# A change to a kernel

A Trainium2 kernel in Tile for eight cores. Each change is traced through the code before it is run; then its result is given, and at the end why.

## The inputs

From the reference program:

~~~python
kernel_name = 'mk_audio_tower_d1_tok_audfeat2048_r4_b63ad5'
~~~

The reference program's inputs, by name, type and shape, before any split over the cores:

~~~text
x: bfloat16 [128, 375, 64]
L0_tok_W: bfloat16 [1024, 512]
L0_tok_b: bfloat16 [512]
L0_tok_g1: bfloat16 [1024]
L0_tok_b1: bfloat16 [1024]
L0_tok_g2: bfloat16 [512]
L0_tok_b2: bfloat16 [512]
L0_attn_Wq: bfloat16 [512, 16, 128]
L0_attn_Wk: bfloat16 [512, 4, 128]
L0_attn_Wv: bfloat16 [512, 4, 128]
L0_attn_Wo: bfloat16 [2048, 512]
L0_ffn_gate_w: bfloat16 [512, 8]
L0_ffn_w1: bfloat16 [8, 512, 448]
L0_ffn_w2: bfloat16 [8, 448, 512]
L0_ffn_w3: bfloat16 [8, 512, 448]
L0_ffn_sw1: bfloat16 [512, 448]
L0_ffn_sw2: bfloat16 [448, 512]
L0_ffn_sw3: bfloat16 [512, 448]
L0_ffn_expert_bias: bfloat16 [8]
~~~

## The kernel

This version passes the check below.

~~~python
from concourse import mybir
import concourse.bass as bass
from concourse.masks import make_identity
from concourse.replica_groups import get_cc_xor_peer_info
F32 = mybir.dt.float32
F32R = mybir.dt.float32r
I32 = mybir.dt.int32
ET = mybir.EngineType
BF = mybir.dt.bfloat16
ACT = mybir.ActivationFunctionType
ALU = mybir.AluOpType
AX = mybir.AxisListType
NB = 16
NP = 23
NT = NB * NP
TS = [(0, 128), (128, 128), (256, 112)]
H, G, D = 16, 4, 128
E, HID = 8, 448
KB = 1024
EW = 3584 + 2048
def input_shard_spec():
    return {"x": (("core_a", "core_b", "hbm"), None, None)}
def kernel(tc, ins, outs):
    nc = tc.nc
    out = outs[0]
    x = ins["x"]
    with tc.sbuf_pool(name="wexp", bufs=1) as o1, tc.sbuf_pool(name="ovB", bufs=1) as ob, \
         tc.sbuf_pool(name="ovC", bufs=1) as oc, \
         tc.sbuf_pool(name="wts", bufs=1) as wp, tc.sbuf_pool(name="act", bufs=1) as ap, \
         tc.sbuf_pool(name="tmp", bufs=2) as tp:
        nc.scalar.preload_act_table_set("natural_log_exp_and_others")
        xt = [o1.tile([128, 1024], BF, name=f"xt{i}", offset=2 * KB * i) for i in range(3)]
        wtok = o1.tile([128, 8, 512], BF, name="wtok", offset=6 * KB)
        wr = o1.tile([128, 8, 512], F32R, name="wr", offset=14 * KB)
        xT = o1.tile([128, 8, NT], F32R, name="xT", offset=30 * KB)
        def load_x(q, i, row, b0, nb, p0, np_):
            src = x[b0:b0 + nb, p0 * 16:(p0 + np_) * 16, :].rearrange("b (p i) f -> b p (i f)", i=16)
            dst = xt[i][row:row + nb * np_, :]
            if nb == 1:
                q.dma_start(out=dst, in_=src[0])
            else:
                q.dma_start(out=dst.rearrange("(b p) f -> b p f", p=np_), in_=src)
        vecs = wp.tile([16, 128], BF, name="vecs")
        brow = wp.tile([1, 512], BF, name="brow")
        pieces = []
        for b in range(NB):
            t0 = b * NP
            while t0 < (b + 1) * NP:
                i = t0 // 128
                t1 = min((b + 1) * NP, (i + 1) * 128)
                pieces.append((i, t0 - i * 128, b, 1, t0 - b * NP, t1 - t0))
                t0 = t1
        nc.sync.dma_start(out=vecs[0:8, :], in_=ins["L0_tok_g1"].rearrange("(k p) -> k p", p=128))
        nc.scalar.dma_start(out=vecs[8:16, :], in_=ins["L0_tok_b1"].rearrange("(k p) -> k p", p=128))
        wsrc = ins["L0_tok_W"].rearrange("(k p) h -> p k h", p=128)
        qs = [nc.sync, nc.scalar]
        load_x(nc.sync, *pieces[0])
        load_x(nc.scalar, *pieces[1])
        for j in range(4):
            qs[j % 2].dma_start(out=wtok[:, 2 * j:2 * j + 2, :], in_=wsrc[:, 2 * j:2 * j + 2, :])
        for j, pc in enumerate(pieces[2:]):
            load_x((nc.sync, nc.gpsimd, nc.scalar, nc.gpsimd, nc.gpsimd)[j % 5], *pc)
        nc.scalar.dma_start(out=brow[:], in_=ins["L0_tok_b"].rearrange("(o h) -> o h", o=1))
        bc = o1.tile([128, 2, 512], BF, name="bc", offset=42 * KB)
        for j, nm in enumerate(["L0_tok_g2", "L0_tok_b2"]):
            nc.gpsimd.dma_start(out=bc[:, j, :], in_=ins[nm][:].partition_broadcast(128))
        ebias = wp.tile([128, 8], BF, name="ebias")
        nc.gpsimd.dma_start(out=ebias[:], in_=ins["L0_ffn_expert_bias"][:].partition_broadcast(128))
        wk = ob.tile([128, 4, 512], BF, name="wk", offset=0)
        nc.sync.dma_start(out=wk[:], in_=ins["L0_attn_Wk"].rearrange("(k p) h d -> p k (h d)", p=128))
        wv = ob.tile([128, 4, 512], BF, name="wv", offset=4 * KB)
        nc.sync.dma_start(out=wv[:], in_=ins["L0_attn_Wv"].rearrange("(k p) h d -> p k (h d)", p=128))
        wq = [oc.tile([128, 4, 512], BF, name=f"wq{g}", offset=4 * g * KB) for g in range(G)]
        qsrc = ins["L0_attn_Wq"].rearrange("(k p) h d -> p k (h d)", p=128)
        for g in range(G):
            nc.sync.dma_start(out=wq[g][:], in_=qsrc[:, :, g * 512:(g + 1) * 512])
        wo = [ob.tile([128, 4, 512], BF, name=f"wo{g}", offset=(8 + 4 * g) * KB) for g in range(G)]
        osrc = ins["L0_attn_Wo"].rearrange("(h p) c -> p h c", p=128)
        for g in range(G):
            nc.sync.dma_start(out=wo[g][:], in_=osrc[:, 4 * g:4 * g + 4, :])
        wg = wp.tile([128, 4, 8], BF, name="wg")
        nc.sync.dma_start(out=wg[:], in_=ins["L0_ffn_gate_w"].rearrange("(k p) e -> p k e", p=128))
        def load_ffn(t, s1, s3, s2):
            a = t[:, 0:3584].rearrange("p (k c) -> p k c", k=4)
            c = t[:, 3584:EW].rearrange("p (k c) -> p k c", k=4)
            s1 = s1.rearrange("(k p) h -> p k h", p=128)
            s3 = s3.rearrange("(k p) h -> p k h", p=128)
            nc.sync.dma_start(out=a[:, :, 0:384], in_=s1[:, :, 0:384])
            nc.sync.dma_start(out=a[:, :, 512:896], in_=s3[:, :, 0:384])
            nc.sync.dma_start(out=a[:, :, 384:448], in_=s3[:, :, 384:448])
            nc.sync.dma_start(out=a[:, :, 448:512], in_=s1[:, :, 384:448])
            nc.sync.dma_start(out=c[:, 0:3, :], in_=s2[0:384, :].rearrange("(k p) c -> p k c", p=128))
            nc.sync.dma_start(out=c[0:64, 3, :], in_=s2[384:448, :])
        wsh = wp.tile([128, EW], BF, name="wsh")
        load_ffn(wsh[:], ins["L0_ffn_sw1"], ins["L0_ffn_sw3"], ins["L0_ffn_sw2"])
        ident = wp.tile([128, 128], BF, name="ident")
        make_identity(nc, ident[:])
        identF = wp.tile([128, 128], F32, name="identF")
        nc.gpsimd.tensor_copy(identF[:], ident[:])
        ones = wp.tile([128, 128], BF, name="ones")
        nc.vector.memset(ones[:], 1.0)
        eps6 = wp.tile([128, 1], F32, name="eps6")
        nc.vector.memset(eps6[:], 1e-6)
        eps5 = wp.tile([128, 1], F32, name="eps5")
        nc.vector.memset(eps5[:], 1e-5)
        lnsc = wp.tile([128, 1], F32, name="lnsc")
        nc.vector.memset(lnsc[:], -0.5 * 4.852030263919617)
        iota8 = wp.tile([128, 3, 8], F32, name="iota8")
        nc.gpsimd.iota(iota8[:], pattern=[[0, 3], [1, 8]], base=0, channel_multiplier=0,
                       allow_small_or_imprecise_dtypes=True)
        wgr = wp.tile([128, 4, 8], F32R, name="wgr")
        tri = wp.tile([128, 128], BF, name="tri")
        nc.gpsimd.memset(tri[:], 1.0)
        nc.gpsimd.affine_select(tri[:], tri[:], pattern=[[1, 128]], compare_op=ALU.is_gt, fill=0.0, base=0,
                                channel_multiplier=-1)
        ones8 = wp.tile([128, 8], F32, name="ones8")
        nc.vector.memset(ones8[:], 1.0)
        slotid = wp.tile([128, 6], F32, name="slotid")
        nc.gpsimd.iota(slotid[:], pattern=[[128, 6]], base=0, channel_multiplier=1, allow_small_or_imprecise_dtypes=True)
        rsel = wp.tile([2, 2, 128], F32, name="rsel")
        nc.vector.tensor_copy(rsel[:], identF[0:2, 0:2].unsqueeze(2).to_broadcast([2, 2, 128]))
        def rstd_of(var, eps, P, nm):
            r = tp.tile([128, 1], F32, name="rs_" + nm, tag="rstd", bufs=6)
            nc.scalar.activation(r[:P], var, ACT.Ln, bias=eps[:P])
            nc.scalar.activation(r[:P], r[:P], ACT.Exp, scale=-0.5)
            return r
        def stats(src_chunks, P):
            nch = len(src_chunks)
            st = tp.tile([128, nch, 6], F32, name="st", tag=f"st{nch}", bufs=3)
            for j, s in enumerate(src_chunks):
                nc.vector.bn_stats(st[:P, j, :], s)
            mv = tp.tile([128, 2], F32, name="mv", tag="mv", bufs=6)
            nc.vector.bn_aggr(mv[:P], st[:P])
            return mv
        def neg_mean_rstd(mv, r, P):
            nb = tp.tile([128, 1], F32, name="nb", tag="nb", bufs=4)
            nc.vector.tensor_scalar(nb[:P], mv[:P, 0:1], r[:P], -1.0, ALU.mult, ALU.mult)
            return nb
        h1 = [ap.tile([128, 512], F32, name=f"h1_{i}") for i in range(3)]
        OC = 16 * KB
        xqT = oc.tile([128, 4, NT], BF, name="xqT", offset=OC)
        xqP = oc.tile([128, 4, NB, 32], BF, name="xqP", offset=OC + 3 * KB)
        kT = oc.tile([128, G, NT], BF, name="kT", offset=OC + 7 * KB)
        vt = oc.tile([128, 4, 512], BF, name="vt", offset=OC + 10 * KB)
        PB = 55 * KB
        oT = oc.tile([128, H, NT], BF, name="oT", offset=OC + 14 * KB)
        nc.gpsimd.memset(xqP[:], 0.0)
        gb = wp.tile([128, 16], F32, name="gb")
        gbr = wp.tile([128, 8, 2], F32R, name="gbr")
        pick1 = wp.tile([1, 2], BF, name="pick1")
        nc.vector.memset(pick1[:], 0.0)
        nc.vector.memset(pick1[:, 1:2], 1.0)
        cs = o1.tile([2, 512], F32R, name="cs", offset=47 * KB)
        with tc.psum_pool(name="ps1", bufs=1) as pp:
            pv_ = pp.tile([128, 16], BF, name="pvec", tag="sm", bufs=2)
            nc.tensor.transpose(pv_[:], vecs[:], ident[0:16, 0:16])
            nc.vector.tensor_copy(gb[:], pv_[:])
            nc.vector.tensor_copy(gbr[:], pv_[:].rearrange("p (t k) -> p k t", t=2))
            for k in range(8):
                if k % 2:
                    nc.scalar.copy(wr[:, k, :], wtok[:, k, :])
                else:
                    nc.vector.tensor_copy(wr[:, k, :], wtok[:, k, :])
            mx_, ep_ = [], []
            def emit_xt(i):
                t0, P = TS[i]
                for q in range(2):
                    ptr = pp.tile([128, 4, 128], BF, name="ptr", tag="tr", bufs=3)
                    for k in range(4):
                        nc.tensor.transpose(ptr[:, k, :P], xt[i][:P, (4 * q + k) * 128:(4 * q + k + 1) * 128], ident[:P, :P])
                    for k in range(4):
                        kk = 4 * q + k
                        if k % 2:
                            nc.scalar.activation(xT[:, kk, t0:t0 + P], ptr[:, k, :P], ACT.Copy, scale=gb[:, kk:kk + 1])
                        else:
                            nc.vector.tensor_scalar_mul(xT[:, kk, t0:t0 + P], ptr[:, k, :P], gb[:, kk:kk + 1])
            def emit_stats(i):
                t0, P = TS[i]
                mv = stats([xt[i][:P, 0:512], xt[i][:P, 512:1024]], P)
                ms = tp.tile([128, 2], F32, name="ms", tag="ms", bufs=3)
                nc.vector.tensor_scalar_mul(ms[:P, 0:1], mv[:P, 0:1], -1.0)
                nc.scalar.activation(ms[:P, 1:2], mv[:P, 1:2], ACT.Ln, bias=eps6[:P])
                nc.scalar.activation(ms[:P, 1:2], ms[:P, 1:2], ACT.Exp, scale=0.5)
                epb = tp.tile([128, 1], F32, name="epb", tag="epb", bufs=3)
                nc.vector.tensor_scalar(epb[:P], mv[:P, 1:2], 1e-6, 1e-6, ALU.add, ALU.mult)
                ep_.append(epb)
                pm = pp.tile([2, 128], F32, name="pm", tag="sm", bufs=2)
                nc.tensor.transpose(pm[:, :P], ms[:P, :], identF[:P, :P])
                al = tp.tile([2, 128], F32R, name="al", tag="al", bufs=3)
                nc.vector.tensor_copy(al[:, :P], pm[:, :P])
                mx_.append(al)
            emit_xt(0)
            emit_xt(1)
            emit_stats(0)
            emit_xt(2)
            emit_stats(1)
            emit_stats(2)
            pcs = pp.tile([2, 512], F32, name="pcs", tag="sm", bufs=2)
            pw = []
            for i, (t0, P) in enumerate(TS):
                ps = pp.tile([128, 512], F32, name="ps", tag="mm", bufs=3)
                for k in range(8):
                    if i == 0:
                        nc.tensor.matmul(pcs[:], gbr[:, k, :], wr[:, k, :], start=(k == 0), stop=False)
                    nc.tensor.matmul(ps[:P], xT[:, k, t0:t0 + P], wr[:, k, :], start=(k == 0), stop=False)
                    if i == 1 and k == 3:
                        nc.tensor.matmul(pw[0][:TS[0][1]], mx_[0][:, :TS[0][1]], cs[:], start=False, stop=True)
                if i == 0:
                    nc.tensor.matmul(pcs[:], pick1[:], brow[:], start=False, stop=True)
                    nc.scalar.copy(cs[:], pcs[:])
                else:
                    nc.tensor.matmul(ps[:P], mx_[i][:, :P], cs[:], start=False, stop=True)
                pw.append(ps)
            hs, rs, ms = [], [], []
            for i, (t0, P) in enumerate(TS):
                mv = stats([pw[i][:P]], P)
                r = tp.tile([128, 1], F32, name="rs_b", tag="rstd", bufs=6)
                nc.scalar.activation(r[:P], mv[:P, 1:2], ACT.Ln, bias=ep_[i][:P])
                nc.scalar.activation(r[:P], r[:P], ACT.Exp, scale=-0.5)
                hh = o1.tile([128, 512], F32, name=f"hh{i}", offset=(51 + 2 * i) * KB)
                nc.vector.scalar_tensor_tensor(hh[:P], pw[i][:P], mv[:P, 0:1], bc[:P, 0, :], ALU.subtract, ALU.mult)
                nc.vector.scalar_tensor_tensor(h1[i][:P], hh[:P], r[:P], bc[:P, 1, :], ALU.mult, ALU.add)
                mv = stats([h1[i][:P]], P)
                r = rstd_of(mv[:P, 1:2], eps5, P, "c")
                nb = neg_mean_rstd(mv, r, P)
                xq = o1.tile([128, 512], BF, name=f"xq{i}", offset=(57 + i) * KB)
                nc.scalar.activation(xq[:P], h1[i][:P], ACT.Identity, bias=nb[:P], scale=r[:P])
                pt2 = pp.tile([128, 4, 128], BF, name="pt2", tag="tr", bufs=3)
                for k in range(4):
                    nc.tensor.transpose(pt2[:, k, :P], xq[:P, k * 128:(k + 1) * 128], ident[:P, :P])
                nc.scalar.copy(xqT[:, :, t0:t0 + P], pt2[:, :, :P])
        h2 = h1
        xfT = oc.tile([128, 4, NT], BF, name="xfT", offset=0)
        xfB = oc.tile([128, 3, 512], BF, name="xfB", offset=9 * KB)
        xfR = oc.tile([128, 4, NT], F32R, name="xfR", offset=3 * KB)
        with tc.psum_pool(name="ps2", bufs=1) as pp:
            def mm_bank():
                return pp.tile([128, 512], F32, name="mmb", tag="mm", bufs=4)
            nc.vector.tensor_copy(xqP[:, :, :, 0:NP], xqT[:].rearrange("p k (b t) -> p k b t", t=NP))
            ks, pks_ = [], []
            for g in range(G):
                pk = mm_bank()
                pks_.append(pk)
                for k in range(4):
                    nc.tensor.matmul(pk[:, :256], wk[:, k, g * 128:(g + 1) * 128], xqT[:, k, :256],
                                     start=(k == 0), stop=(k == 3))
            for g in range(G):
                pk = pks_[g]
                for k in range(4):
                    nc.tensor.matmul(pk[:, 256:NT], wk[:, k, g * 128:(g + 1) * 128], xqT[:, k, 256:NT],
                                     start=(k == 0), stop=(k == 3))
                kr = o1.tile([128, NT], BF, name=f"kr{g}", offset=60 * KB + g * 736)
                nc.vector.tensor_copy(kr[:], pk[:, :NT])
                ksq = o1.tile([128, NT], BF, name=f"ksq{g}", offset=63 * KB + g * 736)
                nc.scalar.activation(ksq[:], pk[:, :NT], ACT.Square)
                ks.append((kr, ksq))
            prob = [o1.tile([92, NB, 32], BF, name=f"prob{g}", offset=PB + g * KB) for g in range(G)]
            for g in range(G):
                nc.gpsimd.memset(prob[g][:], 0.0)
            wx = {}
            def load_expert(e):
                wx[e] = o1.tile([128, EW], BF, name=f"wx{e}", offset=11 * e * KB)
                nc.gpsimd.memset(wx[e][64:128, EW - 512:EW], 0.0)
                load_ffn(wx[e][:], ins["L0_ffn_w1"][e], ins["L0_ffn_w3"][e], ins["L0_ffn_w2"][e])
            for e in (6, 7, 0, 1, 2, 3, 4):
                load_expert(e)
            def emit_k2(g):
                kr, ksq = ks[g]
                pks = pp.tile([128, 512], F32, name="pks", tag="S", bufs=1)
                nc.tensor.matmul(pks[:, :NT], ones[:], ksq[:], start=True, stop=True)
                rk = tp.tile([128, NT], F32, name="rk", tag="rk", bufs=2)
                nc.scalar.activation(rk[:], pks[:, :NT], ACT.Ln, bias=eps6[:], scale=1.0 / 128)
                nc.scalar.activation(rk[:], rk[:], ACT.Exp, scale=-0.5)
                nc.vector.tensor_mul(kT[:, g, :], kr[:], rk[:])
            def emit_v(bb):
                pvv = mm_bank()
                for k in range(4):
                    nc.tensor.matmul(pvv[:], xqP[:, k, 4 * bb:4 * bb + 4, :], wv[:, k, :], start=(k == 0), stop=(k == 3))
                nc.scalar.copy(vt[:, bb, :], pvv[:])
            st_ = {}
            def emit_q(g):
                qT = tp.tile([128, NB, 4, NP], BF, name="qT", tag="qT")
                qsq = tp.tile([128, NB, 4, NP], BF, name="qsq", tag="qsq")
                for hh_ in range(4):
                    pq = mm_bank()
                    for k in range(4):
                        nc.tensor.matmul(pq[:, :NT], wq[g][:, k, hh_ * 128:(hh_ + 1) * 128], xqT[:, k, :NT],
                                         start=(k == 0), stop=(k == 3))
                    pqv = pq[:, :NT].rearrange("p (b t) -> p b t", t=NP)
                    if hh_ % 2 == 0:
                        nc.vector.tensor_copy(qT[:, :, hh_, :], pqv)
                    else:
                        nc.scalar.copy(qT[:, :, hh_, :], pqv)
                nc.vector.tensor_mul(qsq[:], qT[:], qT[:])
                st_["q", g] = (qT, qsq)
            def emit_s(g):
                qT, qsq = st_["q", g]
                pS = pp.tile([92, 512], F32, name="pS", tag="S", bufs=1)
                S = pS[:, 0:NT].rearrange("p (b t) -> p b t", t=NP)
                pr = pS[:, NT:NT + NB]
                for b in range(NB):
                    nc.tensor.matmul(S[:, b, :], qT[:, b], kT[:, g, b * NP:(b + 1) * NP],
                                     start=True, stop=True)
                for b in range(NB):
                    nc.tensor.matmul(pr[:, b:b + 1], qsq[:, b], ones[:, 0:1], start=True, stop=True)
                rq = tp.tile([92, NB], F32, name="rq", tag="rq")
                nc.scalar.activation(rq[:], pr, ACT.Ln, bias=eps6[:92], scale=1.0 / 128)
                nc.scalar.activation(rq[:], rq[:], ACT.Exp, bias=lnsc[:92], scale=-0.5)
                mx = tp.tile([92, NB], F32, name="mx", tag="mx")
                nc.vector.reduce_max(mx[:], S, axis=AX.X)
                sc = tp.tile([92, NB, NP], F32, name="sc", tag="sc")
                nc.vector.tensor_sub(sc[:], S, mx[:].unsqueeze(2).to_broadcast([92, NB, NP]))
                nc.vector.tensor_mul(sc[:], sc[:], rq[:].unsqueeze(2).to_broadcast([92, NB, NP]))
                nc.scalar.activation(sc[:], sc[:], ACT.Exp)
                st_["s", g] = sc
            def emit_p(g):
                sc = st_["s", g]
                sm = tp.tile([92, NB], F32, name="sm", tag="sm")
                nc.vector.reduce_sum(sm[:], sc[:], axis=AX.X)
                nc.vector.reciprocal(sm[:], sm[:])
                nc.vector.tensor_mul(prob[g][:, :, 0:NP], sc[:], sm[:].unsqueeze(2).to_broadcast([92, NB, NP]))
            def emit_t(g):
                pT = pp.tile([128, 4, 92], BF, name="pT", tag="mm", bufs=4)
                for bb in range(4):
                    nc.tensor.transpose(pT[:, bb, :], prob[g][:, 4 * bb:4 * bb + 4, :], ident[:92, :92])
                PT = tp.tile([128, 4, 92], BF, name="PT", tag="PT")
                nc.vector.tensor_copy(PT[:], pT[:])
                st_["t", g] = PT
            def emit_pv(g):
                PT = st_["t", g]
                for j in range(4):
                    po = mm_bank()
                    for bb in range(4):
                        nc.tensor.matmul(po[:, bb * 92:(bb + 1) * 92],
                                         vt[32 * j:32 * j + NP, bb, g * 128:(g + 1) * 128],
                                         PT[32 * j:32 * j + NP, bb, :], start=True, stop=True)
                    dst = oT[:, 4 * g:4 * g + 4, :].rearrange("p h (bb j t) -> p j bb h t", j=4, t=NP)[:, j]
                    src = po[:, :NT].rearrange("p (bb h t) -> p bb h t", h=4, t=NP)
                    if j % 2:
                        nc.scalar.copy(dst, src)
                    else:
                        nc.vector.tensor_copy(dst, src)
            nc.gpsimd.memset(xfB[96:128, 2, :], 0.0)
            pso = [pp.tile([128, 512], F32, name=f"pso{i}", tag=f"wo{i}", bufs=1) for i in range(3)]
            def emit_wo(g, i):
                t0, P = TS[i]
                for h in range(4 * g, 4 * g + 4):
                    nc.tensor.matmul(pso[i][:P], oT[:, h, t0:t0 + P], wo[g][:, h % 4, :], start=(h == 0), stop=(h == H - 1))
            emit_k2(0)
            emit_q(0)
            emit_k2(1)
            emit_v(0)
            emit_v(1)
            emit_k2(2)
            emit_v(2)
            emit_v(3)
            emit_k2(3)
            emit_s(0)
            emit_q(1)
            emit_p(0)
            emit_s(1)
            emit_t(0)
            emit_q(2)
            emit_pv(0)
            emit_p(1)
            emit_s(2)
            emit_t(1)
            emit_q(3)
            emit_pv(1)
            emit_p(2)
            emit_s(3)
            emit_t(2)
            emit_wo(0, 0)
            emit_wo(1, 0)
            emit_pv(2)
            emit_p(3)
            emit_wo(0, 1)
            emit_wo(1, 1)
            emit_wo(2, 0)
            emit_t(3)
            emit_wo(2, 1)
            emit_pv(3)
            emit_wo(3, 0)
            emit_wo(3, 1)
            def emit_ln(i):
                t0, P = TS[i]
                nc.vector.tensor_add(h2[i][:P], pso[i][:P], h1[i][:P])
                mv = stats([h2[i][:P]], P)
                r = rstd_of(mv[:P, 1:2], eps5, P, "d")
                xf = tp.tile([128, 512], F32, name="xf", tag="hh", bufs=2)
                nc.vector.tensor_scalar(xf[:P], h2[i][:P], mv[:P, 0:1], r[:P], ALU.subtract, ALU.mult)
                nc.gpsimd.tensor_copy(xfB[:P, i, :], xf[:P])
                return xf
            def emit_xft(i, xf):
                t0, P = TS[i]
                pt2 = mm_bank()
                p4 = pt2[:].rearrange("p (k t) -> p k t", k=4)
                for k in range(4):
                    nc.tensor.transpose(p4[:, k, :P], xf[:P, k * 128:(k + 1) * 128], identF[:P, :P])
                nc.scalar.copy(xfR[:, :, t0:t0 + P], p4[:, :, :P])
                nc.vector.tensor_copy(xfT[:, :, t0:t0 + P], p4[:, :, :P])
            x0 = emit_ln(0)
            emit_wo(0, 2)
            emit_wo(1, 2)
            emit_wo(2, 2)
            x1 = emit_ln(1)
            emit_xft(0, x0)
            emit_wo(3, 2)
            emit_xft(1, x1)
            x2 = emit_ln(2)
            emit_xft(2, x2)
        load_expert(5)
        nc.vector.tensor_copy(wgr[:], wg[:])
        lg = ap.tile([128, 3, 8], F32, name="lg")
        nc.vector.memset(lg[:], 0.0)
        mine = oc.tile([128, 3, 512], BF, name="mine", offset=12 * KB)
        nc.gpsimd.memset(mine[96:128, 2, :], 0.0)
        every = ob.tile([128, 8, 3, 512], BF, name="every", offset=0)
        s12b = oc.tile([128, 2, NT], F32, name="s12b", offset=3 * KB)
        iota1 = oc.tile([128, NT], F32, name="iota1", offset=6 * KB)
        hS = oc.tile([128, 4, NT], BF, name="hS", offset=OC)
        slF = [oc.tile([128, 4, NT], BF, name=f"slF{i}", offset=OC + (3 + 3 * i) * KB) for i in range(2)]
        bbF = [oc.tile([128, 4, NT], BF, name=f"bbF{i}", offset=OC + (9 + 3 * i) * KB) for i in range(2)]
        yTc = oc.tile([128, 4, 2 * NT + NT], BF, name="yTc", offset=OC + 15 * KB)
        with tc.psum_pool(name="ps4", bufs=1) as pp:
            def mm_bank():
                return pp.tile([128, 512], F32, name="mmc", tag="mm", bufs=5)
            for t in slF + bbF:
                nc.gpsimd.memset(t[:], 0.0)
            nc.gpsimd.iota(iota1[:], pattern=[[1, NT]], base=1, channel_multiplier=0, allow_small_or_imprecise_dtypes=True)
            ytb = [pp.tile([128, 512], F32, name=f"ytb{i}") for i in range(2)]
            for t in ytb:
                nc.vector.memset(t[:], 0.0)
            def shared_mm(c0, c1):
                n = c1 - c0
                a = wsh[:, 0:3584].rearrange("p (k c) -> p k c", k=4)
                banks = []
                for j, col in enumerate((0, 512, 128, 640, 256, 768, 384)):
                    pw = ytb[j - 5] if j >= 5 else mm_bank()
                    for k in range(4):
                        nc.tensor.matmul(pw[:, :n], a[:, k, col:col + 128], xfT[:, k, c0:c1], start=(k == 0), stop=(k == 3))
                    banks.append(pw)
                return banks
            def shared_act(banks, c0, c1):
                n = c1 - c0
                for m in range(4):
                    sl = slF[m % 2]
                    pa = banks[2 * m]
                    if m < 3:
                        pg = banks[2 * m + 1]
                        nc.scalar.activation(sl[:, m, c0:c1], pa[:, :n], ACT.Silu)
                        nc.vector.tensor_mul(hS[:, m, c0:c1], sl[:, m, c0:c1], pg[:, :n])
                    else:
                        nc.scalar.activation(sl[0:64, m, c0:c1], pa[64:128, :n], ACT.Silu)
                        nc.vector.tensor_mul(hS[0:64, m, c0:c1], sl[0:64, m, c0:c1], pa[0:64, :n])
            def shared_out(i):
                t0, P = TS[i]
                c = wsh[:, 3584:EW].rearrange("p (k c) -> p k c", k=4)
                py = mm_bank()
                for k in range(4):
                    hi = 64 if k == 3 else 128
                    nc.tensor.matmul(py[:P], hS[0:hi, k, t0:t0 + P], c[0:hi, k, :], start=(k == 0), stop=(k == 3))
                nc.vector.tensor_add(h2[i][:P], py[:P], h2[i][:P])
            pl = pp.tile([128, 3, 8], F32, name="pl", tag="pl")
            for i, (t0, P) in enumerate(TS):
                for k in range(4):
                    nc.tensor.matmul(pl[:P, i, :], xfR[:, k, t0:t0 + P], wgr[:, k, :], start=(k == 0), stop=(k == 3))
                nc.vector.tensor_copy(lg[:P, i, :], pl[:P, i, :])
                if i == 1:
                    bk1 = shared_mm(0, 256)
            def sm_tile(nm, w=8):
                return tp.tile([128, 3, w], F32, name=nm, tag=nm, bufs=1)
            def b8(t):
                return t[:].to_broadcast([128, 3, 8])
            nm = sm_tile("nm", 1)
            nc.vector.tensor_reduce(nm[:], lg[:], axis=AX.X, op=ALU.max)
            se = sm_tile("se")
            nc.vector.tensor_sub(se[:], lg[:], b8(nm))
            nc.scalar.activation(se[:], se[:], ACT.Exp)
            shared_act(bk1, 0, 256)
            bk2 = shared_mm(256, NT)
            ssum = sm_tile("ssum", 1)
            nc.vector.reduce_sum(ssum[:], se[:], axis=AX.X)
            nc.vector.reciprocal(ssum[:], ssum[:])
            nc.vector.tensor_mul(se[:], se[:], b8(ssum))
            sb_ = sm_tile("sb_")
            nc.vector.tensor_add(sb_[:], se[:], ebias[:].unsqueeze(1).to_broadcast([128, 3, 8]))
            picks = []
            for rnd in range(2):
                m = sm_tile(f"m{rnd}", 1)
                nc.vector.tensor_reduce(m[:], sb_[:], axis=AX.X, op=ALU.max)
                eq = sm_tile(f"eq{rnd}")
                nc.vector.tensor_tensor(eq[:], sb_[:], b8(m), ALU.is_lt)
                nc.vector.scalar_tensor_tensor(eq[:], eq[:], 16.0, iota8[:], ALU.mult, ALU.add)
                ix = sm_tile(f"ix{rnd}", 1)
                nc.vector.tensor_reduce(ix[:], eq[:], axis=AX.X, op=ALU.min)
                oh = sm_tile(f"oh{rnd}")
                nc.vector.tensor_tensor(oh[:], iota8[:], b8(ix), ALU.is_equal)
                picks.append(oh)
                if rnd == 0:
                    nc.vector.scalar_tensor_tensor(sb_[:], oh[:], -1e30, sb_[:], ALU.mult, ALU.add)
            msk = tp.tile([128, 3, 8], BF, name="msk", tag="msk", bufs=1)
            nc.vector.tensor_add(msk[:], picks[0][:], picks[1][:])
            shared_act(bk2, 256, NT)
            pos = pp.tile([128, 4, 8], F32, name="pos", tag="pl")
            for i, (t0, P) in enumerate(TS):
                nc.tensor.matmul(pos[:, 3, :], ones[:P, :], msk[:P, i, :], start=(i == 0), stop=(i == 2))
            for i, (t0, P) in enumerate(TS):
                for j in range(i + 1):
                    Pj = TS[j][1]
                    lt = tri if i == j else ones
                    nc.tensor.matmul(pos[:P, i, :], lt[:Pj, :P], msk[:Pj, j, :], start=(j == 0), stop=(j == i))
            cnt = tp.tile([128, 8], F32, name="cnt", tag="cnt", bufs=1)
            nc.vector.tensor_copy(cnt[:], pos[:, 3, :])
            ci = tp.tile([128, 16], I32, name="ci", tag="ci", bufs=1)
            nc.vector.tensor_scalar(ci[:, 0:8], cnt[:], 1.0, None, ALU.max)
            tpos = sm_tile("tpos")
            nc.vector.memset(tpos[:], 0.0)
            for i, (t0, P) in enumerate(TS):
                nc.vector.scalar_tensor_tensor(tpos[:P, i, :], pos[:P, i, :], 1.0, msk[:P, i, :], ALU.add, ALU.mult)
            base = tp.tile([128, 8], F32, name="base", tag="base", bufs=1)
            nc.vector.tensor_tensor_scan(base[:], ones8[:], cnt[:], 0.0, ALU.mult, ALU.add)
            nc.vector.tensor_sub(base[:], base[:], cnt[:])
            nc.vector.tensor_copy(ci[:, 8:16], base[:])
            ok = "counts of one core's 368 tokens"
            _, nv = nc.values_load_multi_w_load_instructions(
                ci[0:1, 0:8], engines=(ET.PE, ET.Activation, ET.DVE), min_val=1, max_val=NT,
                skip_runtime_bounds_check_because=ok)
            _, bv = nc.values_load_multi_w_load_instructions(
                ci[0:1, 8:16], engines=(ET.Activation, ET.DVE), min_val=0, max_val=2 * NT,
                skip_runtime_bounds_check_because=ok)
            have = set()
            def dyn(eng, a, e):
                if (eng.engine, e) not in have:
                    have.add((eng.engine, e))
                    eng.move_shape([eng.shape_register(e)], [[(1, nv[e])]])
                return a.shape_from_register(eng.shape_register(e))
            Ps, xss, hts = {}, {}, {}
            for i in range(3):
                shared_out(i)
            def emit_P(e):
                Pe = tp.tile([128, 3, NT], BF, name="Pe", tag="hh", bufs=2)
                eng = nc.vector
                for i, (t0, P) in enumerate(TS):
                    o_, i_ = Pe[:, i, :], iota1[:]
                    if e > 0:
                        o_, i_ = dyn(eng, o_, e), dyn(eng, i_, e)
                    eng.tensor_scalar(o_, i_, tpos[:, i, e:e + 1], se[:, i, e:e + 1], ALU.is_equal, ALU.mult)
                Ps[e] = Pe
            def emit_gather(e):
                Pe = Ps[e]
                xs = tp.tile([128, 4, NT], BF, name="xs", tag="qT")
                for c in range(4):
                    pgx = mm_bank()
                    for i, (t0, P) in enumerate(TS):
                        nc.tensor.matmul(dyn(nc.tensor, pgx[:, :NT], e), xfB[:, i, c * 128:(c + 1) * 128],
                                         dyn(nc.tensor, Pe[:, i, :], e), start=(i == 0), stop=(i == 2))
                    nc.scalar.activation(dyn(nc.scalar, xs[:, c, :], e), dyn(nc.scalar, pgx[:, :NT], e), ACT.Copy)
                xss[e] = xs
            def emit_in(e, m):
                xs = xss[e]
                a = wx[e][:, 0:3584].rearrange("p (k c) -> p k c", k=4)
                sl, bb = slF[e % 2], bbF[e % 2]
                pa = mm_bank()
                cols = [(pa, m * 128)]
                if m < 3:
                    pg = mm_bank()
                    cols.append((pg, 512 + m * 128))
                for pw, c0 in cols:
                    for k in range(4):
                        nc.tensor.matmul(dyn(nc.tensor, pw[:, :NT], e), a[:, k, c0:c0 + 128],
                                         dyn(nc.tensor, xs[:, k, :], e), start=(k == 0), stop=(k == 3))
                if m < 3:
                    nc.scalar.activation(dyn(nc.scalar, sl[:, m, :], e), dyn(nc.scalar, pa[:, :NT], e), ACT.Silu)
                    nc.vector.tensor_copy(dyn(nc.vector, bb[:, m, :], e), dyn(nc.vector, pg[:, :NT], e))
                else:
                    nc.scalar.activation(dyn(nc.scalar, sl[0:64, m, :], e), dyn(nc.scalar, pa[64:128, :NT], e), ACT.Silu)
                    nc.vector.tensor_copy(dyn(nc.vector, bb[0:64, m, :], e), dyn(nc.vector, pa[0:64, :NT], e))
                if m == 0:
                    hts[e] = tp.tile([128, 4, NT], BF, name="ht", tag="qsq")
                if m % 2:
                    nc.vector.tensor_mul(hts[e][:, m - 1:m + 1, :], sl[:, m - 1:m + 1, :], bb[:, m - 1:m + 1, :])
            def emit_out(e, c):
                ht = hts[e]
                c2 = wx[e][:, 3584:EW].rearrange("p (k c) -> p k c", k=4)
                yb = ytb[c % 2]
                for k in range(4):
                    nc.tensor.matmul(dyn(nc.tensor, yb[:, :NT], e), c2[:, k, c * 128:(c + 1) * 128],
                                     dyn(nc.tensor, ht[:, k, :], e), start=(k == 0), stop=(k == 3))
                if c == 3:
                    nc.vector.tensor_copy(yTc[:, c, bass.ds(bv[e], NT)], yb[:, :NT])
                else:
                    nc.scalar.copy(yTc[:, c, bass.ds(bv[e], NT)], yb[:, :NT])
            emit_P(0)
            emit_P(1)
            emit_gather(0)
            emit_gather(1)
            sa = sm_tile("sa")
            nc.vector.memset(sa[:], 0.0)
            for i, (t0, P) in enumerate(TS):
                nc.vector.tensor_add(sa[:P, i, :], pos[:P, i, :], base[:P])
            s12 = tp.tile([128, 2, 3], F32, name="s12", tag="s12", bufs=1)
            for r in range(2):
                nc.vector.tensor_mul(picks[r][:], picks[r][:], sa[:])
                nc.vector.reduce_sum(s12[:, r, :], picks[r][:], axis=AX.X)
            psT = pp.tile([2, NT], F32, name="psT", tag="pl")
            for i, (t0, P) in enumerate(TS):
                nc.tensor.transpose(psT[:, t0:t0 + P], s12[:P, :, i], identF[:P, :P])
            s12T = tp.tile([2, NT], F32, name="s12T", tag="sc")
            nc.vector.tensor_copy(s12T[:], psT[:])
            for r in range(2):
                pb = mm_bank()
                nc.tensor.matmul(pb[:, :NT], rsel[:, r, :], s12T[:], start=True, stop=True)
                nc.vector.tensor_copy(s12b[:, r, :], pb[:, :NT])
            PT = []
            for s_ in range(6):
                t1 = tp.tile([128, NT], BF, name="t1", tag="PTa", bufs=2)
                nc.gpsimd.tensor_scalar(t1[:], s12b[:, 0, :], slotid[:, s_:s_ + 1], None, ALU.is_equal)
                t2 = tp.tile([128, NT], BF, name="t2", tag="PTb", bufs=6)
                nc.gpsimd.tensor_scalar(t2[:], s12b[:, 1, :], slotid[:, s_:s_ + 1], None, ALU.is_equal)
                nc.gpsimd.tensor_add(t2[:], t2[:], t1[:])
                PT.append(t2)
            for e in range(E):
                if e + 2 < E:
                    emit_P(e + 2)
                for m in range(4):
                    emit_in(e, m)
                    if e >= 1 and m >= 1:
                        emit_out(e - 1, m - 1)
                if e + 2 < E:
                    emit_gather(e + 2)
                if e >= 1:
                    emit_out(e - 1, 3)
            for c in range(4):
                emit_out(E - 1, c)
            ysl = oc.tile([128, 6, 512], BF, name="ysl", offset=0)
            SW = [128] * 5 + [2 * NT - 640]
            for s_ in range(6):
                w = SW[s_]
                pt = pp.tile([128, 512], BF, name="pty", tag="mm", bufs=5)
                for c in range(4):
                    nc.tensor.transpose(pt[:w, c * 128:(c + 1) * 128], yTc[:, c, s_ * 128:s_ * 128 + w], ident[:])
                if s_ % 2:
                    nc.scalar.copy(ysl[:w, s_, :], pt[:w])
                else:
                    nc.vector.tensor_copy(ysl[:w, s_, :], pt[:w])
            for i, (t0, P) in enumerate(TS):
                py = mm_bank()
                for s_ in range(6):
                    w = SW[s_]
                    nc.tensor.matmul(py[:P], PT[s_][:w, t0:t0 + P], ysl[:w, s_, :], start=(s_ == 0), stop=(s_ == 5))
                nc.vector.tensor_add(mine[:P, i, :], py[:P], h2[i][:P])
        of = out.rearrange("(r b) p c -> r (b p) c", r=8)
        with tc.collective(replica_groups=[list(range(8))], shared_outs=[every[:]], sems=3) as cc:
            for arm in tc.SwitchCoreId([ET.Pool, ET.SP]):
                rank = arm.logical % 8
                if rank != 0:
                    info = get_cc_xor_peer_info(arm.logical, rank, node_id_4=arm.node_id_4)
                    for i, (t0, P) in enumerate(TS):
                        cc.remote_dma(every[:, rank, i, :], mine[:, i, :], remote_sem=cc.sems[i],
                                      pid=info.peer_pid, routing_id=info.peer_routing_id,
                                      dma_engine_mask=info.peer_dma_mask)
                else:
                    cc.wait_entry_barrier(synchronizes=[every[:]])
                    need = sum(bin(get_cc_xor_peer_info(arm.logical + r, r, node_id_4=arm.node_id_4).peer_dma_mask).count("1")
                               for r in range(1, 8))
                    for i, (t0, P) in enumerate(TS):
                        nc.sync.dma_start(out=of[0, t0:t0 + P, :], in_=mine[:P, i, :])
                        cc.wait_inc(cc.sems[i], need, acquire=[every[:, :, i, :]])
                        nc.sync.dma_start(out=of[1:8, t0:t0 + P, :].rearrange("r p c -> p r c"), in_=every[:P, 1:8, i, :])
~~~

## The check

Each version is built for the chip and then run in the instruction-level simulator with its race detector on. The run must end, and the outputs must be finite and agree with the reference within bounds. A version can fail by a data race, a semaphore race, a deadlock, NaN or inf, wrong values, a read of memory that it has not written, or a refusal by the build. The simulator fills memory that was never written with NaN and refuses most reads of bytes that still belong to an earlier tile. Tile gives a tile its slot at its first write; tiles of one tag take their slots in the order in which the code first writes them, while other ready work may be reordered; a deadlock over slots is found when the kernel is built.

## Change 1, to the kernel above

~~~diff
--- before.py
+++ after.py
@@ -1,3 +1,4 @@
+from contextlib import ExitStack
 from concourse import mybir
 import concourse.bass as bass
 from concourse.masks import make_identity
@@ -29,6 +30,8 @@
          tc.sbuf_pool(name="wts", bufs=1) as wp, tc.sbuf_pool(name="act", bufs=1) as ap, \
          tc.sbuf_pool(name="tmp", bufs=2) as tp:
         nc.scalar.preload_act_table_set("natural_log_exp_and_others")
+        ident = wp.tile([128, 128], BF, name="ident")
+        make_identity(nc, ident[:])
         xt = [o1.tile([128, 1024], BF, name=f"xt{i}", offset=2 * KB * i) for i in range(3)]
         wtok = o1.tile([128, 8, 512], BF, name="wtok", offset=6 * KB)
         wr = o1.tile([128, 8, 512], F32R, name="wr", offset=14 * KB)
@@ -54,12 +57,14 @@
         nc.scalar.dma_start(out=vecs[8:16, :], in_=ins["L0_tok_b1"].rearrange("(k p) -> k p", p=128))
         wsrc = ins["L0_tok_W"].rearrange("(k p) h -> p k h", p=128)
         qs = [nc.sync, nc.scalar]
-        load_x(nc.sync, *pieces[0])
-        load_x(nc.scalar, *pieces[1])
+        for j in range(4):
+            load_x(qs[j % 2], *pieces[j])
+        for j in range(4, 12):
+            load_x(nc.gpsimd, *pieces[j])
         for j in range(4):
             qs[j % 2].dma_start(out=wtok[:, 2 * j:2 * j + 2, :], in_=wsrc[:, 2 * j:2 * j + 2, :])
-        for j, pc in enumerate(pieces[2:]):
-            load_x((nc.sync, nc.gpsimd, nc.scalar, nc.gpsimd, nc.gpsimd)[j % 5], *pc)
+        for j in range(12, len(pieces)):
+            load_x(qs[j % 2], *pieces[j])
         nc.scalar.dma_start(out=brow[:], in_=ins["L0_tok_b"].rearrange("(o h) -> o h", o=1))
         bc = o1.tile([128, 2, 512], BF, name="bc", offset=42 * KB)
         for j, nm in enumerate(["L0_tok_g2", "L0_tok_b2"]):
@@ -93,10 +98,8 @@
             nc.sync.dma_start(out=c[0:64, 3, :], in_=s2[384:448, :])
         wsh = wp.tile([128, EW], BF, name="wsh")
         load_ffn(wsh[:], ins["L0_ffn_sw1"], ins["L0_ffn_sw3"], ins["L0_ffn_sw2"])
-        ident = wp.tile([128, 128], BF, name="ident")
-        make_identity(nc, ident[:])
         identF = wp.tile([128, 128], F32, name="identF")
-        nc.gpsimd.tensor_copy(identF[:], ident[:])
+        nc.vector.tensor_copy(identF[:], ident[:])
         ones = wp.tile([128, 128], BF, name="ones")
         nc.vector.memset(ones[:], 1.0)
         eps6 = wp.tile([128, 1], F32, name="eps6")
@@ -152,16 +155,18 @@
         nc.vector.memset(pick1[:, 1:2], 1.0)
         cs = o1.tile([2, 512], F32R, name="cs", offset=47 * KB)
         with tc.psum_pool(name="ps1", bufs=1) as pp:
+            mstack = ExitStack()
+            mstack.enter_context(tc.manual_schedule(engines={ET.PE, ET.DVE, ET.Activation}))
+            warm = o1.tile([128, 512], BF, name="warm", offset=60 * KB)
+            nc.vector.memset(warm[:], 0.0)
+            pwm = pp.tile([128, 512], F32, name="pwm", tag="mm", bufs=3)
+            for j in range(10):
+                nc.tensor.matmul(pwm[:], warm[:, 0:128], warm[:], start=True, stop=True)
             pv_ = pp.tile([128, 16], BF, name="pvec", tag="sm", bufs=2)
             nc.tensor.transpose(pv_[:], vecs[:], ident[0:16, 0:16])
             nc.vector.tensor_copy(gb[:], pv_[:])
             nc.vector.tensor_copy(gbr[:], pv_[:].rearrange("p (t k) -> p k t", t=2))
-            for k in range(8):
-                if k % 2:
-                    nc.scalar.copy(wr[:, k, :], wtok[:, k, :])
-                else:
-                    nc.vector.tensor_copy(wr[:, k, :], wtok[:, k, :])
-            mx_, ep_ = [], []
+            mx_, ep_ = {}, {}
             def emit_xt(i):
                 t0, P = TS[i]
                 for q in range(2):
@@ -183,52 +188,89 @@
                 nc.scalar.activation(ms[:P, 1:2], ms[:P, 1:2], ACT.Exp, scale=0.5)
                 epb = tp.tile([128, 1], F32, name="epb", tag="epb", bufs=3)
                 nc.vector.tensor_scalar(epb[:P], mv[:P, 1:2], 1e-6, 1e-6, ALU.add, ALU.mult)
-                ep_.append(epb)
+                ep_[i] = epb
+                mx_[i] = ms
+            def emit_al(i):
+                t0, P = TS[i]
                 pm = pp.tile([2, 128], F32, name="pm", tag="sm", bufs=2)
-                nc.tensor.transpose(pm[:, :P], ms[:P, :], identF[:P, :P])
+                nc.tensor.transpose(pm[:, :P], mx_[i][:P, :], identF[:P, :P])
                 al = tp.tile([2, 128], F32R, name="al", tag="al", bufs=3)
                 nc.vector.tensor_copy(al[:, :P], pm[:, :P])
-                mx_.append(al)
+                mx_[i] = al
+            def conv(k):
+                if k % 2:
+                    nc.scalar.copy(wr[:, k, :], wtok[:, k, :])
+                else:
+                    nc.vector.tensor_copy(wr[:, k, :], wtok[:, k, :])
+            pcs = pp.tile([2, 512], F32, name="pcs", tag="cs", bufs=1)
+            pw = [pp.tile([128, 512], F32, name=f"ps{i}", tag="mm", bufs=3) for i in range(3)]
+            def mm_tok(i, k):
+                t0, P = TS[i]
+                nc.tensor.matmul(pw[i][:P], xT[:, k, t0:t0 + P], wr[:, k, :], start=(k == 0), stop=False)
+            def aug(i):
+                t0, P = TS[i]
+                nc.tensor.matmul(pw[i][:P], mx_[i][:, :P], cs[:], start=False, stop=True)
             emit_xt(0)
+            for k in range(4):
+                conv(k)
             emit_xt(1)
+            for k in range(4, 8):
+                conv(k)
+            for k in range(8):
+                nc.tensor.matmul(pcs[:], gbr[:, k, :], wr[:, k, :], start=(k == 0), stop=False)
+                mm_tok(0, k)
+            nc.tensor.matmul(pcs[:], pick1[:], brow[:], start=False, stop=True)
             emit_stats(0)
             emit_xt(2)
+            nc.scalar.copy(cs[:], pcs[:])
+            emit_al(0)
+            for k in range(2):
+                mm_tok(1, k)
+            aug(0)
             emit_stats(1)
+            emit_al(1)
+            for k in range(2, 8):
+                mm_tok(1, k)
+            aug(1)
             emit_stats(2)
-            pcs = pp.tile([2, 512], F32, name="pcs", tag="sm", bufs=2)
-            pw = []
-            for i, (t0, P) in enumerate(TS):
-                ps = pp.tile([128, 512], F32, name="ps", tag="mm", bufs=3)
-                for k in range(8):
-                    if i == 0:
-                        nc.tensor.matmul(pcs[:], gbr[:, k, :], wr[:, k, :], start=(k == 0), stop=False)
-                    nc.tensor.matmul(ps[:P], xT[:, k, t0:t0 + P], wr[:, k, :], start=(k == 0), stop=False)
-                    if i == 1 and k == 3:
-                        nc.tensor.matmul(pw[0][:TS[0][1]], mx_[0][:, :TS[0][1]], cs[:], start=False, stop=True)
-                if i == 0:
-                    nc.tensor.matmul(pcs[:], pick1[:], brow[:], start=False, stop=True)
-                    nc.scalar.copy(cs[:], pcs[:])
-                else:
-                    nc.tensor.matmul(ps[:P], mx_[i][:, :P], cs[:], start=False, stop=True)
-                pw.append(ps)
-            hs, rs, ms = [], [], []
-            for i, (t0, P) in enumerate(TS):
+            emit_al(2)
+            for k in range(8):
+                mm_tok(2, k)
+            aug(2)
+            mvs, rr, xqs = {}, {}, {}
+            def st_a(i):
+                t0, P = TS[i]
                 mv = stats([pw[i][:P]], P)
                 r = tp.tile([128, 1], F32, name="rs_b", tag="rstd", bufs=6)
                 nc.scalar.activation(r[:P], mv[:P, 1:2], ACT.Ln, bias=ep_[i][:P])
                 nc.scalar.activation(r[:P], r[:P], ACT.Exp, scale=-0.5)
+                mvs[i], rr[i] = mv, r
+            def st_b(i):
+                t0, P = TS[i]
                 hh = o1.tile([128, 512], F32, name=f"hh{i}", offset=(51 + 2 * i) * KB)
-                nc.vector.scalar_tensor_tensor(hh[:P], pw[i][:P], mv[:P, 0:1], bc[:P, 0, :], ALU.subtract, ALU.mult)
-                nc.vector.scalar_tensor_tensor(h1[i][:P], hh[:P], r[:P], bc[:P, 1, :], ALU.mult, ALU.add)
+                nc.vector.scalar_tensor_tensor(hh[:P], pw[i][:P], mvs[i][:P, 0:1], bc[:P, 0, :], ALU.subtract, ALU.mult)
+                nc.vector.scalar_tensor_tensor(h1[i][:P], hh[:P], rr[i][:P], bc[:P, 1, :], ALU.mult, ALU.add)
                 mv = stats([h1[i][:P]], P)
-                r = rstd_of(mv[:P, 1:2], eps5, P, "c")
-                nb = neg_mean_rstd(mv, r, P)
+                rr[i] = rstd_of(mv[:P, 1:2], eps5, P, "c")
+                mvs[i] = mv
+            def st_n(i):
+                t0, P = TS[i]
                 xq = o1.tile([128, 512], BF, name=f"xq{i}", offset=(57 + i) * KB)
-                nc.scalar.activation(xq[:P], h1[i][:P], ACT.Identity, bias=nb[:P], scale=r[:P])
+                nc.vector.tensor_scalar(xq[:P], h1[i][:P], mvs[i][:P, 0:1], rr[i][:P], ALU.subtract, ALU.mult)
                 pt2 = pp.tile([128, 4, 128], BF, name="pt2", tag="tr", bufs=3)
                 for k in range(4):
                     nc.tensor.transpose(pt2[:, k, :P], xq[:P, k * 128:(k + 1) * 128], ident[:P, :P])
                 nc.scalar.copy(xqT[:, :, t0:t0 + P], pt2[:, :, :P])
+            st_a(0)
+            st_b(0)
+            st_a(1)
+            st_n(0)
+            st_b(1)
+            st_a(2)
+            st_n(1)
+            st_b(2)
+            st_n(2)
+            mstack.close()
         h2 = h1
         xfT = oc.tile([128, 4, NT], BF, name="xfT", offset=0)
         xfB = oc.tile([128, 3, 512], BF, name="xfB", offset=9 * KB)
@@ -342,10 +384,13 @@
                         nc.vector.tensor_copy(dst, src)
             nc.gpsimd.memset(xfB[96:128, 2, :], 0.0)
             pso = [pp.tile([128, 512], F32, name=f"pso{i}", tag=f"wo{i}", bufs=1) for i in range(3)]
+            def emit_res(i):
+                t0, P = TS[i]
+                nc.tensor.matmul(pso[i][:P], identF[:P, :P], h1[i][:P], start=True, stop=False)
             def emit_wo(g, i):
                 t0, P = TS[i]
                 for h in range(4 * g, 4 * g + 4):
-                    nc.tensor.matmul(pso[i][:P], oT[:, h, t0:t0 + P], wo[g][:, h % 4, :], start=(h == 0), stop=(h == H - 1))
+                    nc.tensor.matmul(pso[i][:P], oT[:, h, t0:t0 + P], wo[g][:, h % 4, :], start=False, stop=(h == H - 1))
             emit_k2(0)
             emit_q(0)
             emit_k2(1)
@@ -369,6 +414,8 @@
             emit_pv(1)
             emit_p(2)
             emit_s(3)
+            for i in range(3):
+                emit_res(i)
             emit_t(2)
             emit_wo(0, 0)
             emit_wo(1, 0)
@@ -380,35 +427,46 @@
             emit_t(3)
             emit_wo(2, 1)
             emit_pv(3)
+            emit_wo(0, 2)
+            mstack = ExitStack()
+            mstack.enter_context(tc.manual_schedule(engines={ET.PE, ET.DVE, ET.Activation}))
             emit_wo(3, 0)
             emit_wo(3, 1)
-            def emit_ln(i):
-                t0, P = TS[i]
-                nc.vector.tensor_add(h2[i][:P], pso[i][:P], h1[i][:P])
-                mv = stats([h2[i][:P]], P)
-                r = rstd_of(mv[:P, 1:2], eps5, P, "d")
+            mvs, rr, xfs = {}, {}, {}
+            def ln_a(i):
+                t0, P = TS[i]
+                mvs[i] = stats([pso[i][:P]], P)
+                rr[i] = rstd_of(mvs[i][:P, 1:2], eps5, P, "d")
+            def ln_b(i):
+                t0, P = TS[i]
                 xf = tp.tile([128, 512], F32, name="xf", tag="hh", bufs=2)
-                nc.vector.tensor_scalar(xf[:P], h2[i][:P], mv[:P, 0:1], r[:P], ALU.subtract, ALU.mult)
+                nc.vector.tensor_scalar(xf[:P], pso[i][:P], mvs[i][:P, 0:1], rr[i][:P], ALU.subtract, ALU.mult)
                 nc.gpsimd.tensor_copy(xfB[:P, i, :], xf[:P])
-                return xf
-            def emit_xft(i, xf):
-                t0, P = TS[i]
+                xfs[i] = xf
+            def ln_t(i):
+                t0, P = TS[i]
+                xf = xfs[i]
                 pt2 = mm_bank()
                 p4 = pt2[:].rearrange("p (k t) -> p k t", k=4)
                 for k in range(4):
                     nc.tensor.transpose(p4[:, k, :P], xf[:P, k * 128:(k + 1) * 128], identF[:P, :P])
                 nc.scalar.copy(xfR[:, :, t0:t0 + P], p4[:, :, :P])
                 nc.vector.tensor_copy(xfT[:, :, t0:t0 + P], p4[:, :, :P])
-            x0 = emit_ln(0)
-            emit_wo(0, 2)
+            ln_a(0)
             emit_wo(1, 2)
+            ln_a(1)
+            ln_b(0)
             emit_wo(2, 2)
-            x1 = emit_ln(1)
-            emit_xft(0, x0)
             emit_wo(3, 2)
-            emit_xft(1, x1)
-            x2 = emit_ln(2)
-            emit_xft(2, x2)
+            ln_t(0)
+            ln_b(1)
+            ln_a(2)
+            ln_t(1)
+            ln_b(2)
+            ln_t(2)
+            for i, (t0, P) in enumerate(TS):
+                nc.scalar.copy(h2[i][:P], pso[i][:P])
+            mstack.close()
         load_expert(5)
         nc.vector.tensor_copy(wgr[:], wg[:])
         lg = ap.tile([128, 3, 8], F32, name="lg")
@@ -430,7 +488,7 @@
             nc.gpsimd.iota(iota1[:], pattern=[[1, NT]], base=1, channel_multiplier=0, allow_small_or_imprecise_dtypes=True)
             ytb = [pp.tile([128, 512], F32, name=f"ytb{i}") for i in range(2)]
             for t in ytb:
-                nc.vector.memset(t[:], 0.0)
+                nc.vector.memset(t[:, 256:NT], 0.0)
             def shared_mm(c0, c1):
                 n = c1 - c0
                 a = wsh[:, 0:3584].rearrange("p (k c) -> p k c", k=4)
~~~

### Trace

1. Hunks, in order.
 - `ExitStack` is imported. `ident` and `make_identity` move to the top.
 - The `load_x` queues are reshuffled over `pieces`.
 - `identF` is now copied by `nc.vector`.
 - In `ps1`: a manual schedule over PE, DVE and Activation; a new SBUF tile `warm` (60 KB, 1 KB per partition) and a new PSUM tile `pwm` in tag `mm`; `mx_` and `ep_` become dicts; `emit_al` is split off; `pcs` goes from tag `sm` to a new tag `cs`; `pw` is made up front; the token matmuls and norm stages are reordered; `xq` moves to DVE.
 - In `ps2`: `emit_res` puts `h1` into `pso` with `start=True`, `emit_wo` uses `start=False`, and `ln_a/ln_b` read `pso`. A final scalar copy writes `h2`.
 - In `ps4`: the `ytb` memset covers only `256:NT`.

2. Loads. 16 items of 23 tokens give 368. Item 5 covers 115..138 and is cut at 128; item 11 covers 253..276 and is cut at 256. So `pieces` has 18 entries. The loops cover 0..3, 4..11 and 12..17: all 18, each once. Piece 17 goes to `qs[1]`. No row of `xt` that is read is left unwritten.

3. `ident` is created in `wp` before its first reads in `identF` and the transposes. `nc.vector.tensor_copy(identF[:], ident[:])` is an SBUF-to-SBUF copy with a cast, legal on DVE. Nothing reads `ident` under the old position only.

4. Is `warm` safe at 60 KB? `xq2` sits at 59 KB and is 1 KB long, so it ends at 60 KB. `kr0` starts at 60 KB, and is written after the warm matmuls in PE order through `pk`. `nc.vector.memset(warm[:], 0.0)` writes before the ten matmuls read, and Tile orders overlapping accesses. The values are zero, so no NaN arises.

5. PSUM tags of `ps1`, with one 2 KiB bank per padded slot:
 - `sm`: `pvec` and `pm`, both still `bufs=2`: 2 banks.
 - `tr`: `ptr` and `pt2`, `bufs=3`: 3 banks.
 - `mm`: `pwm` and `ps0..ps2`, `bufs=3`: 3 banks.
 - `cs`: `pcs = pp.tile([2, 512], F32, name="pcs", tag="cs", bufs=1)`: 512 x 4 = 2048 bytes, 1 bank.
 The sum is 2 + 3 + 3 + 1 = 9 banks, or 18432 bytes per partition. Before the change `pcs` shared `sm`, and the sum was 2 + 3 + 3 = 8. The Trainium skill's page "PSUM — Partial Sum Buffer" gives 8 banks of 2 KiB in each partition, 16384 bytes.

6. Could the ninth bank be avoided by small tiles sharing one? `pvec` holds 32 bytes, `pm` 512, `ptr` 1024; unpadded, 2 x 512 + 3 x 1024 + 3 x 2048 + 2048 = 12288 bytes would fit. But a PSUM tile of up to 2 KiB per partition is padded to one bank, and each tag owns its own `bufs` slots, so unpadded sizes do not count. The neighbours agree: `ps2` has `mm` 4, `S` 1, `wo0..2` 3, which is 8; `ps4` has `mm` 5, `ytb` 2, `pl` 1, which is 8. Every pool was already filled to the last bank, and no other PSUM pool is open alongside `ps1`. No line reduces `sm` or `tr` to make room. The pool asks for one bank more than exists.

7. Slot order in `mm`, were there room: first writes are `pwm`, `ps0`, `ps1`, `ps2`. `ps2` takes the slot of `pwm`, whose last access is the tenth warm matmul, earlier on PE. `ps2`'s first write is `mm_tok(2, 0)`, so no cycle forms. In `sm`: `pvec`, `pm0`, `pm1`, `pm2`; `pm1` reuses nothing, and `pm2` needs what `emit_al(0)` has already drained.

8. Program order under the manual schedule. ACT does `nc.scalar.copy(cs[:], pcs[:])` after `emit_xt(2)`; PE issued the `pcs` group before the transposes of `emit_xt(2)`. `aug(0)` waits for `al` 0 and `cs`, both written by earlier lines on DVE and ACT. In `tr`, `emit_xt(1)`'s second `ptr` reuses the slot of `emit_xt(0)`'s first, whose readers precede it on both engines. Closed by the order of the calls.

9. `emit_res` accumulation. For `i = 0`: `emit_res(0)` with `start=True`, then `emit_wo(0..3, 0)` with `start=False`, stop at `h == 15`. For `i = 2`: res, then `emit_wo(0,2)`, `(1,2)`, `(2,2)`, `(3,2)`. Each `pso` has its own bank, so no foreign `start` clears its bits. Both operands of the residual matmul are F32, like `rsel` with `s12T`. `identF.T @ h1` is `h1`, so the sum equals the former add.

10. `ln_b(2)` needs an `xf` slot of tag `hh`, `bufs=2`; `xf0` is last read by `ln_t(0)` and a Pool copy, both earlier. The final `nc.scalar.copy(h2[i][:P], pso[i][:P])` follows all four `emit_wo` calls and overwrites `h1` after `emit_res` has read it; the data dependence orders that.

11. Does the smaller `ytb` memset leave NaN? `shared_mm(0, 256)` puts `j = 5` and `j = 6` into `ytb[0]` and `ytb[1]`, columns 0..255, all 128 partitions. The memset covers 256..367. `emit_out` reads `yb[:, :NT]`, 0..367. Every column has a writer before that read.

12. Weighing. Data flow, slot order and coverage hold in the traced places. The one fault is the bank total of `ps1`: 9 needed, 8 present, independent of schedule and met at the build, before any simulation. The forecast is a refusal for lack of PSUM space.

Verdict before the run: the build refuses it (chance of passing: 5 in 100).

### Result

The version was refused by the build.

~~~text
ValueError: Not enough space for pool "ps1" with 18 kb per partition, max_allocated=0 in MemoryType.PSUM. There was 8 banks left
Pool allocated at kernel.py:178
~~~

## Trying a fix

Step 5 found this fault. The message's 18 kb for pool "ps1" is its nine banks, against the 8 banks left, and the new tag `cs` of `pcs` sets it off. A repair must remove one bank; returning `pcs` to `sm` keeps every buffer count and the new order.

~~~diff
--- before.py
+++ after.py
@@ -203,5 +203,5 @@
                 else:
                     nc.vector.tensor_copy(wr[:, k, :], wtok[:, k, :])
-            pcs = pp.tile([2, 512], F32, name="pcs", tag="cs", bufs=1)
+            pcs = pp.tile([2, 512], F32, name="pcs", tag="sm", bufs=2)
             pw = [pp.tile([128, 512], F32, name=f"ps{i}", tag="mm", bufs=3) for i in range(3)]
             def mm_tok(i, k):
~~~

The total of `ps1` becomes 2 + 3 + 3 = 8 banks. First writes in `sm` are `pvec`, `pcs`, `pm` 0, 1 and 2. `pm` 0 can take the slot of `pvec`, and `pm` 1 that of `pcs`, whose last reader `nc.scalar.copy(cs[:], pcs[:])` precedes `emit_al(1)`; no cycle is seen. The remaining risk is a fault that the refusal hid, in the manual schedules, the residual matmul or the narrower `ytb` memset, each of which traces clean. Chance of passing: 86 in 100.

The patched version passed the check.

The run confirms eight banks and a clean pass, which it gives for the simulator; the patched version was not run on a chip. The patch cures the fault for the check and gives up only the bank of its own for `pcs`. A later `pm` must wait for the copy into `cs`, but `aug(0)`, earlier on PE, already waits for it. `ps2` and `ps4` already total eight. The run tested no other hunk alone.

## Why change 1 failed

What decides is the sum of slots, not of bytes: each PSUM tile of up to 2 KiB per partition is padded to one bank, a tag reserves `bufs` slots of its own, and a partition has 8 banks of 2 KiB, the last by the Trainium skill's PSUM page. Before the change `pcs` shared `sm`, so the pool filled exactly those eight. `pwm` costs nothing more, since it joins `mm`.

On a chip. The build refuses this version, so no program exists and nothing reaches a chip.

The trace in hindsight. The forecast was right, and step 5 decided it; step 6 rightly refused to share banks between small tiles.

Step 7 is false in "`pm1` reuses nothing". `sm` has two slots in the failing version, and `pvec`, `pm0` and `pm1` are three tiles, so by `pm1` a slot is being reused. `pvec` and `pm0` are drained by earlier DVE copies, so no cycle forms there. In the patched version `pcs` joins them, drained by `nc.scalar.copy(cs[:], pcs[:])` before `emit_al(1)`.

The first build stopped at the pool, so its result tests none of steps 7 to 11. The patched version keeps the lines that steps 8 to 11 trace, and it passed with them.

To carry over. When a change gives a PSUM tile a tag of its own, add up `bufs` over all tags of the pool, one bank per slot for tiles of up to 2 KiB, and compare with the 8 banks less those of other open PSUM pools.
